# A change to a kernel

A Trainium2 kernel in Tile for eight cores. Each change is traced through the code before it is run; then its result is given, and at the end why.

## The inputs

From the reference program:

~~~python
kernel_name = 'mk_adj_resnorm_d1_adj_r2_91486c'
_drawn_inputs = setup_float32
def setup_float32(seed: int=0):
    np.random.seed(seed)
    _w = jnp.asarray
    def _rec_inputs():
        import jax
        import jax.numpy as jnp
        _gk = jax.random.key(0)
        x = -0.0005207 + 1.001 * jax.random.normal(jax.random.fold_in(_gk, 1), (4096, 128), jnp.float32)
        _w = (1.0 + jnp.arange(4096, dtype=jnp.float32)) ** (-0.5)
        _w = _w / _w.mean()
        _pij = jnp.clip(0.000976562 * _w[:, None] * _w[None, :], 0.0, 1.0)
        _a = jax.random.uniform(jax.random.fold_in(_gk, 2), (4096, 4096)) < _pij
        _a = jnp.logical_or(_a, jnp.eye(4096, dtype=bool))
        _af = _a.astype(jnp.float32)
        _af = _af * jax.random.uniform(jax.random.fold_in(_gk, 3), (4096, 4096), jnp.float32, 0.05, 1)
        adj = _af
        return (x, adj)
    x, adj = _rec_inputs()
    def _L0_gnn_setup():
        import jax, jax.numpy as jnp
        import numpy as np
        N = 4096
        D = 128
        L = 3
        def _cxin_conv(x, a, eps, W, b):
            ax = a @ x
            h = ax + (1.0 + eps[0]) * ax
            for i in range(L):
                h = jax.nn.relu(h @ W[i].T + b[i])
            return h
        key = jax.random.key(0)
        ks = jax.random.split(key, 8)
        s = 1.0 / np.sqrt(D)
        return {'x1': jax.random.normal(ks[0], (N, D), jnp.float32), 'x2': jax.random.normal(ks[1], (N, D), jnp.float32), 'G1': jax.random.uniform(ks[2], (N, N), jnp.float32), 'G2': jax.random.uniform(ks[3], (N, N), jnp.float32), 'eps1': jnp.zeros((1,), jnp.float32), 'eps2': jnp.zeros((1,), jnp.float32), 'W1': jax.random.normal(ks[4], (L, D, D), jnp.float32) * s, 'b1': jnp.zeros((L, D), jnp.float32), 'W2': jax.random.normal(ks[5], (L, D, D), jnp.float32) * s, 'b2': jnp.zeros((L, D), jnp.float32), 'Wm': jax.random.normal(ks[6], (D, 2 * D), jnp.float32) * (1.0 / np.sqrt(2 * D)), 'bm': jnp.zeros((D,), jnp.float32)}
    _L0_gnn_all = _L0_gnn_setup()
    _L0_gnn_in = {k: v for k, v in _L0_gnn_all.items() if k in ('x2', 'eps1', 'eps2', 'W1', 'b1', 'W2', 'b2', 'Wm', 'bm')}
    del _L0_gnn_all
    return {'x': x, 'adj': adj, 'L0_gnn_x2': _L0_gnn_in['x2'], 'L0_gnn_eps1': _L0_gnn_in['eps1'], 'L0_gnn_eps2': _L0_gnn_in['eps2'], 'L0_gnn_W1': _L0_gnn_in['W1'], 'L0_gnn_b1': _L0_gnn_in['b1'], 'L0_gnn_W2': _L0_gnn_in['W2'], 'L0_gnn_b2': _L0_gnn_in['b2'], 'L0_gnn_Wm': _L0_gnn_in['Wm'], 'L0_gnn_bm': _L0_gnn_in['bm']}
def setup_float32(seed=0):
    import zlib
    import numpy as np
    out = dict(_drawn_inputs(seed))
    spreads = {'L0_gnn_b1': (0.0, 0.1), 'L0_gnn_b2': (0.0, 0.1), 'L0_gnn_bm': (0.0, 0.1)}
    factors = {}
    for name, (base, spread) in spreads.items():
        noise = np.random.default_rng([zlib.crc32(name.encode()), seed]).standard_normal(out[name].shape)
        drawn = base * np.exp(spread * noise) if base else spread * noise
        out[name] = jnp.asarray(drawn.astype(out[name].dtype))
    for name, factor in factors.items():
        out[name] = (out[name] * factor).astype(out[name].dtype)
    return out
def setup_inputs():
    return {k: jnp.asarray(v).astype(jnp.bfloat16) for k, v in setup_float32(0).items()}
~~~

## The kernel

This version passes the check below.

~~~python
import concourse.bass as bass
import concourse.tile as tile
from concourse import mybir
from concourse.libnrt import PhysicalAddress, get_dma_mask_from_physical, logical_to_physical_core_id
from concourse.masks import make_identity
BF = mybir.dt.bfloat16
F32 = mybir.dt.float32
U32 = mybir.dt.uint32
ACTF = mybir.ActivationFunctionType
ALU = mybir.AluOpType
EPS = 1e-5
NQ = [4, 4, 4, 2, 2]
NB = len(NQ)
LOADS = ["x00", "a00", "x01", "a01", "x02", "x03", "a02", "w", "a03", "a04",
         "x10", "a10", "x11", "x12", "a11", "x13", "a12", "p", "a13", "a14"]
def input_shard_spec():
    return {"adj": (("core_a", "core_b", "hbm"), None)}
def kernel(tc, ins, outs):
    nc = tc.nc
    adj, x1, x2 = ins["adj"], ins["x"], ins["L0_gnn_x2"]
    out = outs[0]
    adj_g = [adj[0:384, :].rearrange("(ii g) (s a c) -> s g a ii c", g=12, s=2, a=4)] + [
        adj[r:r + 64, :].rearrange("(ii g) (s a c) -> s g a ii c", g=2, s=2, a=4) for r in (384, 448)]
    def adj_piece(s, k, q):
        return adj_g[0][s, 3 * q + k] if k < 3 else adj_g[k - 2][s, q]
    with tc.sbuf_pool(name="sb", bufs=1) as pool, tc.psum_pool(name="ps", bufs=1) as ps:
        ar = {(s, k, q): pool.tile([128, 512], BF, name=f"ar{s}_{k}_{q}")
              for s in range(2) for k in range(NB) for q in range(NQ[k])}
        at = [[pool.tile([128, 8, 32 * NQ[k]], U32, name=f"at{s}_{k}") for k in range(NB)] for s in range(2)]
        xs = [[pool.tile([128, 16, 128], BF, name=f"xs{s}_{w}") for w in range(2)] for s in range(2)]
        wnat = [pool.tile([128, 3, 128], BF, name=f"wnat{w}") for w in range(2)]
        wmnat = pool.tile([128, 2, 128], BF, name="wmnat")
        bnat = pool.tile([6, 128], BF, name="bnat")
        bmz = pool.tile([128, 128], BF, name="bmz")
        epsr = pool.tile([128, 2], BF, name="epsr")
        sc = pool.tile([128, 2], F32, name="sc")
        ident = pool.tile([128, 128], BF, name="ident")
        ones = pool.tile([128, 128], BF, name="ones")
        epsc = pool.tile([128, 1], F32, name="epsc")
        dummy = pool.tile([128, 512], BF, name="dummy")
        warm = pool.tile([128, 1], F32, name="warm")
        wt = [pool.tile([128, 384], BF, name=f"wt{w}") for w in range(2)]
        wmt = pool.tile([128, 2, 128], BF, name="wmt")
        bt = pool.tile([128, 6], F32, name="bt")
        xresA = pool.tile([128, 3, 128], BF, name="xresA")
        xresB = pool.tile([128, 128], BF, name="xresB")
        minA = pool.tile([128, 3, 128], BF, name="minA")
        minB = [pool.tile([64, 128], BF, name=f"minB{k}") for k in range(2)]
        everyA = pool.tile([128, 8, 384], BF, name="everyA")
        everyB = [pool.tile([64, 8, 128], BF, name=f"everyB{k}") for k in range(2)]
        xv = [[x[2048 * s:2048 * (s + 1), :].rearrange("(p b) d -> p b d", b=16) for x in (x1, x2)] for s in range(2)]
        def load_weights():
            for w, name in enumerate(("L0_gnn_W1", "L0_gnn_W2")):
                nc.sync.dma_start(out=wnat[w][:], in_=ins[name][:, :, :].flatten().rearrange("(p k d) -> p k d", k=3, d=128))
            nc.sync.dma_start(out=wmnat[:], in_=ins["L0_gnn_Wm"][:, :].rearrange("o (h d) -> o h d", h=2))
            with nc.allow_non_contiguous_dma(reason="two scalars"):
                for w, name in enumerate(("L0_gnn_eps1", "L0_gnn_eps2")):
                    nc.sync.dma_start(out=epsr[:, w:w + 1], in_=ins[name][:].rearrange("(o d) -> o d", o=1).to_broadcast([128, 1]))
            nc.sync.dma_start(out=bnat[0:3, :], in_=ins["L0_gnn_b1"][:, :])
            nc.sync.dma_start(out=bnat[3:6, :], in_=ins["L0_gnn_b2"][:, :])
            nc.sync.dma_start(out=bmz[0:1, :], in_=ins["L0_gnn_bm"][:].rearrange("(o d) -> o d", o=1))
        def load_residual():
            pid = nc.gpsimd.partition_id()
            nc.gpsimd.dma_start(out=xresA[:], in_=x1[bass.ds(pid * 512, 384), :].rearrange("(p e) d -> p e d", e=3))
            nc.gpsimd.dma_start(out=xresB[:], in_=x1[bass.ds(pid * 512 + 384, 128), :])
        arrive = {}
        def load_all():
            t_hw, t_sw, done_hw, done_sw, bus = 0.25, 0.6, [], [], 0.0
            first = True
            for ld in LOADS:
                if ld == "w":
                    load_weights()
                    t_hw += 4.0
                    bus += 1.0
                    arrive[ld] = t_hw + 3.0
                    make_identity(nc, ident[:])
                    continue
                if ld == "p":
                    load_residual()
                    bus += 0.5
                    continue
                s, k = int(ld[1]), int(ld[2])
                if ld[0] == "x":
                    pieces = [(xs[s][w][:, 4 * k:4 * k + 4, :], xv[s][w][:, 4 * k:4 * k + 4, :]) for w in range(2)]
                    c_hw, c_sw = 0.38, 0.54
                else:
                    pieces = [(ar[s, k, q][:], adj_piece(s, k, q)) for q in range(NQ[k])]
                    c_hw, c_sw = 0.55, 0.64
                for n, (o, i) in enumerate(pieces):
                    i_hw = max([t_hw] + [d + 0.9 for d in done_hw[-8:-7]]) + c_hw
                    i_sw = max([t_sw] + [d + 0.9 for d in done_sw[-8:-7]]) + c_sw
                    if i_hw + 0.6 <= i_sw + 0.8:
                        eng, t_hw, at_bus, log = nc.sync, i_hw, i_hw + 0.6, done_hw
                    else:
                        eng, t_sw, at_bus, log = nc.gpsimd, i_sw, i_sw + 0.8, done_sw
                    if first:
                        eng, first = nc.scalar, False
                    bus = max(bus, at_bus) + 0.4
                    log.append(bus)
                    eng.dma_start(out=o, in_=i)
                    arrive[ld, n] = bus + 0.95
        acc = [None] * NB
        done = [0] * NB
        def transpose(s, k, q):
            nc.vector.transpose(
                out=at[s][k][:].rearrange("p b (ii q) -> p b q ii", q=NQ[k])[:, :, q],
                in_=ar[s, k, q][:].bitcast(U32).rearrange("p (jj b) -> p b jj", b=8))
        def mm(s, k, b):
            for w in range(2):
                rhs = at[s][k][:, b // 2].bitcast(BF).rearrange("p (i e) -> p e i", e=2)[:, b % 2]
                done[k] += 1
                nc.tensor.matmul(acc[k][:, w], lhsT=xs[s][w][:, b, :], rhs=rhs, start=(done[k] == 1), stop=(done[k] == 64))
        def weights():
            nc.vector.tensor_scalar_add(out=sc[:], in0=epsr[:], scalar1=2.0)
            for w in range(2):
                wps = ps.tile([128, 3, 128], BF, name=f"hp{w}")
                for k in range(3):
                    nc.tensor.transpose(wps[:, k, :], wnat[w][:, k, :], ident[:])
                nc.scalar.copy(out=wt[w][:].rearrange("p (o k) -> p k o", k=3), in_=wps[:])
                nc.vector.tensor_scalar_mul(out=wt[w][:, 0:128], in0=wt[w][:, 0:128], scalar1=sc[:, w:w + 1])
            wps = ps.tile([128, 3, 128], BF, name="wps")
            for k in range(2):
                nc.tensor.transpose(wps[:, k, :], wmnat[:, k, :], ident[:])
            nc.tensor.transpose(wps[:, 2, 0:6], bnat[:], ident[0:6, 0:6])
            nc.scalar.copy(out=wmt[:], in_=wps[:, 0:2])
            nc.scalar.copy(out=bt[:], in_=wps[:, 2, 0:6])
        def mlp(k):
            n = 32 * NQ[k]
            ax = pool.tile([128, 2, n], BF, name=f"ax{k}")
            nc.scalar.copy(out=ax[:], in_=acc[k][:])
            h = [ax[:, 0], ax[:, 1]]
            yield 0.6
            for l in range(3):
                for w in range(2):
                    hp = ps.tile([128, n], F32, name=f"hp{w}")[:]
                    nc.tensor.matmul(hp, lhsT=wt[w][:, 128 * l:128 * l + 128], rhs=h[w], start=True, stop=True)
                    t = pool.tile([128, n], BF, name=f"h{k}_{w}_{l}")
                    h[w] = t[:]
                    if w == 0:
                        nc.scalar.activation(out=t[:], in_=hp, func=ACTF.Relu, bias=bt[:, l:l + 1])
                    else:
                        nc.vector.tensor_scalar(out=t[:], in0=hp, scalar1=bt[:, 3 + l:4 + l], scalar2=0.0,
                                                op0=ALU.add, op1=ALU.max)
                if l == 2:
                    yp = ps.tile([n, 128], F32, name=("wps", "acc0", "acc1", "wps", "acc2")[k])
                    xr, c = (xresA[:, k, :], 0) if k < 3 else (xresB[:], 64 * (k - 3))
                    nc.tensor.matmul(yp[:], lhsT=ident[:, c:c + n], rhs=xr, start=True, stop=False)
                    nc.tensor.matmul(yp[:], lhsT=ones[:, 0:n], rhs=bmz[:], start=False, stop=False)
                yield 0.75
            o = minA[:, k, :] if k < 3 else minB[k - 3][:]
            for w in range(2):
                nc.tensor.matmul(yp[:], lhsT=h[w], rhs=wmt[:, w, :], start=False, stop=(w == 1))
            st = pool.tile([n, 6], F32, name=f"st{k}")
            mv = pool.tile([n, 2], F32, name=f"mv{k}")
            rs = pool.tile([n, 1], F32, name=f"rs{k}")
            nc.vector.bn_stats(out=st[:], in_=yp[:])
            yield 0.5
            nc.vector.bn_aggr(out=mv[:], in_=st[:])
            nc.scalar.activation(out=rs[:], in_=mv[:, 1:2], func=ACTF.Sqrt, bias=epsc[0:n, :])
            yield 0.6
            nc.vector.reciprocal(out=rs[:], in_=rs[:])
            nc.vector.tensor_scalar(out=o, in0=yp[:], scalar1=mv[:, 0:1], scalar2=rs[:],
                                    op0=ALU.subtract, op1=ALU.mult)
        def emit():
            nc.scalar.activation(out=warm[:], in_=epsc[:], func=ACTF.Sqrt, bias=epsc[:])
            wrm = ps.tile([128, 512], F32, name="hp0")
            for _ in range(8):
                nc.tensor.matmul(wrm[:], lhsT=dummy[:, 0:128], rhs=dummy[:], start=True, stop=True)
            flips = sorted((t, int(ld[0][1]), int(ld[0][2]), ld[1]) for ld, t in arrive.items() if ld[0][0] == "a")
            units = [(s, k, c) for s in range(2) for k in range(NB) for c in range(4)]
            now, dve = 0.7 + 8 * 0.427, 0.0
            flipped, running, prepared = {}, [], False
            def flip():
                nonlocal dve
                t, s, k, q = flips.pop(0)
                transpose(s, k, q)
                dve = max(dve, t) + 0.34
                flipped[s, k, q] = dve + 0.1
            def advance():
                nonlocal now, prepared
                while flips and flips[0][0] <= now + 0.3:
                    flip()
                if not prepared and arrive["w"] <= now:
                    prepared = True
                    weights()
                    now += 0.6
                for item in list(running):
                    if item[0] <= now:
                        step = next(item[1], None)
                        if step is None:
                            running.remove(item)
                        else:
                            if step > 0.7:
                                now += 0.13
                            item[0] = now + step
            def ready(u):
                s, k, c = u
                if any((s, k, q) not in flipped for q in range(NQ[k])):
                    return max(t for t, s1, k1, q in flips if (s1, k1) == (s, k)) + 0.5
                return max([arrive[f"x{s}{c}", w] for w in range(2)] + [flipped[s, k, q] for q in range(NQ[k])])
            while units:
                u = min(units, key=lambda u: max(ready(u), now))
                units.remove(u)
                s, k, c = u
                if acc[k] is None:
                    acc[k] = ps.tile([128, 2, 32 * NQ[k]], F32, name=f"acc{k}")
                while any((s, k, q) not in flipped for q in range(NQ[k])):
                    flip()
                at_ready = ready(u)
                while not prepared and at_ready > now + 0.15:
                    nc.tensor.matmul(wrm[:, 0:128], lhsT=dummy[:, 0:128], rhs=dummy[:, 0:128], start=True, stop=True)
                    now += 0.066 if now > 5 else 0.107
                for b in range(4 * c, 4 * c + 4):
                    advance()
                    mm(s, k, b)
                    now = max(now, at_ready) + 0.132 * NQ[k] / 4
                if done[k] == 64:
                    g = mlp(k)
                    running.append([now + next(g), g])
            while running:
                now = max(now, min(i[0] for i in running))
                advance()
        def gather(cc, parts):
            for arm in tc.SwitchCoreId([mybir.EngineType.Pool, mybir.EngineType.SP, mybir.EngineType.Activation]):
                rank = arm.logical % 8
                root = arm.logical - rank
                phys = [logical_to_physical_core_id(root + r, arm.node_id_4, trn_type="TRN2") for r in range(8)]
                if rank == 0:
                    cc.wait_entry_barrier(synchronizes=[e[:] for _, e, _ in parts])
                    total = sum(bin(get_dma_mask_from_physical(p, phys[0])).count("1") for p in phys[1:])
                    for sem, (mi, ev, o) in zip(cc.sems, parts):
                        nc.scalar.dma_start(out=o[:, 0], in_=mi)
                        cc.wait_inc(sem, total, acquire=[ev[:]])
                        nc.sync.dma_start(out=o[:, 1:8], in_=ev[:, 1:8])
                else:
                    pa = PhysicalAddress.from_phys(phys[0], node_id=arm.node_id_4)
                    mask = get_dma_mask_from_physical(arm.pa.phys, phys[0])
                    for sem, (mi, ev, o) in zip(cc.sems, parts):
                        cc.remote_dma(ev[:, rank], mi, remote_sem=sem, pid=pa.pnc, routing_id=pa.rid, dma_engine_mask=mask)
        ov = out[:, :].rearrange("(r i) d -> r i d", r=8)
        parts = [(minA[:].rearrange("p e d -> p (e d)"), everyA, ov[:, 0:384].rearrange("r (p e) d -> p r (e d)", e=3))]
        parts += [(minB[k][:], everyB[k], ov[:, 384 + 64 * k:448 + 64 * k].rearrange("r p d -> p r d")) for k in range(2)]
        E = mybir.EngineType
        with tc.manual_schedule(engines={E.PE, E.Activation, E.DVE, E.SP, E.Pool}):
            nc.vector.memset(dummy[:], 0.0)
            nc.vector.memset(epsc[:], EPS)
            nc.vector.memset(bmz[:], 0.0)
            nc.vector.memset(ones[:], 0.0)
            nc.vector.memset(ones[0:1, :], 1.0)
            load_all()
            with tc.collective(replica_groups=[list(range(8))], shared_outs=[e[:] for _, e, _ in parts], sems=3) as cc:
                emit()
                gather(cc, parts)
~~~

## The check

Each version is built for the chip and then run in the instruction-level simulator with its race detector on. The run must end, and the outputs must be finite and agree with the reference within bounds. A version can fail by a data race, a semaphore race, a deadlock, NaN or inf, wrong values, a read of memory that it has not written, or a refusal by the build. The simulator fills memory that was never written with NaN and refuses most reads of bytes that still belong to an earlier tile. Tile gives a tile its slot at its first write; tiles of one tag take their slots in the order in which the code first writes them, while other ready work may be reordered; a deadlock over slots is found when the kernel is built. The race detector takes semaphore waits and drains, with what follows from them, as order. Queue order serves between TensorE's matmuls and transposes, except in the row-tile case below; on another engine it does not order a compute instruction's write after an earlier compute instruction's read, whatever the distance. It also counts as data races, when nothing orders them, two engines on one PSUM bank and 32-partition quadrant, reads included; two matmuls from different row tiles of one tiling mode into one bank and quadrant; and two Pool instructions in which different Q7 cores both read or both write the same 16 partitions, the cores being counted from each operand's start partition. A wait on an engine's compute instruction covers its earlier compute instructions. Most reads of SBUF or PSUM bytes last written under another tensor's name are refused, padding included.

## Change 1, to the kernel above

~~~diff
--- before.py
+++ after.py
@@ -11,8 +11,8 @@
 EPS = 1e-5
 NQ = [4, 4, 4, 2, 2]
 NB = len(NQ)
-LOADS = ["x00", "a00", "x01", "a01", "x02", "x03", "a02", "w", "a03", "a04",
-         "x10", "a10", "x11", "x12", "a11", "x13", "a12", "p", "a13", "a14"]
+LOADS = ["x01", "x03", "a01", "x00", "x02", "a04", "a03", "a00", "a02", "w", "x12", "a12", "a13", "x11", "x10", "x13",
+         "p", "a10", "a11", "a14"]
 def input_shard_spec():
     return {"adj": (("core_a", "core_b", "hbm"), None)}
 def kernel(tc, ins, outs):
@@ -70,14 +70,17 @@
             for ld in LOADS:
                 if ld == "w":
                     load_weights()
-                    t_hw += 4.0
-                    bus += 1.0
-                    arrive[ld] = t_hw + 3.0
+                    t_hw = max([t_hw] + [d + 0.9 for d in done_hw[-8:-7]]) + 3.0
+                    bus += 0.95
+                    done_hw += [bus] * 3
+                    arrive[ld] = t_hw + 2.5
                     make_identity(nc, ident[:])
                     continue
                 if ld == "p":
                     load_residual()
+                    t_sw += 1.3
                     bus += 0.5
+                    arrive[ld] = bus + 1.5
                     continue
                 s, k = int(ld[1]), int(ld[2])
                 if ld[0] == "x":
~~~

### Trace

1. Hunks.
 - Hunk 1 permutes `LOADS`: all twenty names are kept. Row blocks 2 and 3 of half 1 (`a12`, `a13`) now load before `a10` and `a11`. It touches the DMA issue order, `arrive`, and through `emit()` the order of every matmul, hence the PSUM tags `acc0..acc4`, `wps`, `hp0`, `hp1`.
 - Hunk 2, branch "w": changes the estimates `t_hw`, `bus`, `done_hw`, `arrive["w"]`. No instruction is altered.
 - Hunk 2, branch "p": adds 1.3 to `t_sw` and a new key `arrive["p"]`.

2. Does the new key break a consumer? `flips` filters on `ld[0][0] == "a"`; for "p" that character is "p", so it is skipped. `int(ld[0][1])` is evaluated only after the filter. `ready` looks up tuples only. Closed.

3. Are all tiles still loaded? x00..x03, x10..x13, a00..a04, a10..a14, w and p each occur once. All loaded bytes read by `transpose`, `mm`, `weights` and `mlp` have their writers ahead of them, since `load_all()` comes before `emit()`. The very first DMA is still moved to `nc.scalar` by `if first`. Closed.

4. PSUM tags with `bufs=1`. Eight tags take the eight banks: hp0, hp1, wps, acc0..acc4. The output tile is `name=("wps", "acc0", "acc1", "wps", "acc2")[k]`. So `yp` of k=1 takes the slot of acc[0], k=2 takes that of acc[1], and k=4 takes that of acc[2]. That needs block 1 to be accumulated and copied by `nc.scalar.copy(out=ax[:], in_=acc[k][:])` before block 2 reaches `l == 2`. Question: does the emitted order still grant this when a12 precedes a11? `emit()` is driven by the time model, so the model is run by hand.

5. `load_all`, first trips. Start t_hw=0.25, t_sw=0.6, bus=0. x01 piece 0: i_hw=0.63, bus=1.63, arrive 2.58. Piece 1: i_hw=1.01, bus=2.03, arrive 2.98. x03 piece 0: hw 1.99 against sw 1.94, so gpsimd, bus=2.43. From there the bus is the limit and each piece adds 0.4. The a01 pieces arrive at 4.18 to 5.38, x00 at 6.18, x02 at 6.98, a04 at 7.78, a03 at 8.58, a00 at 10.18, a02 at 11.78 (bus 10.83).

6. Branch "w": t_hw = max(6.93, 6.53) + 3.0 = 9.93, bus=11.78, arrive["w"]=12.43. Then the last pieces arrive as follows: x12 at 13.53, a12 at 15.13, a13 at 15.93, x11 at 16.73, x10 at 17.53, x13 at 18.33 (bus 17.38). "p" moves the bus to 17.88. The a10 pieces arrive at 19.23, 19.63, 20.03, 20.43; a11 at 20.83, 21.23, 21.63, 22.03; a14 at 22.43, 22.83.

7. `emit`, half 0. `now` starts at 4.116. Units (0,k,c) run as a01, a04, a03, a00, a02 arrive. Each unit adds 8 to `done[k]`, so each acc reaches 32 after half 0. All five acc tiles are first written here and hold their slots. `weights()` is emitted once now passes 12.43, before any `mlp`; `wrm` is written only while `not prepared`, so tag hp0 changes hands properly.

8. `emit`, half 1, middle trip. Units (1,2,c) become ready at about 15.6 (c=2), 16.73 (c=1), 17.53 (c=0), 18.33 (c=3); the (1,3,c) units keep the same pace. At c=3 both k=2 and k=3 tie at 18.33 and the earlier list entry, k=2, is taken. Four steps of 0.132 give now=18.86 and `done[2]` = 64. `mlp(2)` starts: the `ax2` copy is emitted and the generator is due at 19.46. Then (1,3,3) ends at 19.12, `done[3]` = 64, and `mlp(3)` is due at 19.72. At this moment done[0] = done[1] = done[4] = 32.

9. Next unit: (1,0,0), the smallest ready value at 20.43 + 0.5 = 20.93. After its flips at_ready is about 20.87. The first mm leaves now=21.00. The next `advance()` runs layer 0 of mlp(2), due again at 21.88, and layer 0 of mlp(3), due at 22.01, with now=21.26. Near 21.92 both run layer 1; mlp(2) is due at 22.80 and mlp(3) at 22.93, now=22.18. The mms of (1,0,1) and (1,0,2) follow, now=22.31, 22.44, 22.57, 22.70, 22.84.

10. At about 22.84, during unit (1,0,2), `advance()` steps mlp(2) into l=2. It emits `yp = ps.tile([n, 128], F32, name="acc1")` and `nc.tensor.matmul(yp[:], lhsT=ident[:, c:c + n], ...)`. Is acc[1] released by then? done[1] is still 32; no (1,1,c) unit has been emitted, as a11's last piece arrives at 22.03 and the units of k=0 come first in the list at equal readiness. The 32 remaining matmuls into acc[1] and the `ax1` copy, its last reader, all come later in the code.

11. Consequence. The yp matmul on TensorE needs the one acc1 slot, which is released only after the `ax1` copy on ScalarE. That copy needs the `stop=(done[k] == 64)` matmul of acc[1], which stands behind the yp matmul in TensorE's own stream under `tc.manual_schedule`. The PSUM page of the Trainium skill states that MATMULs start and complete in program order, so no MATMUL behind it can overtake. The cycle is: yp(2) waits for ax1, ax1 waits for acc[1]'s last matmul, and that matmul waits for yp(2).

12. Is the finding sensitive to small errors in the hand model? acc[1] needs all four (1,1,c) units after about 22.5, each 0.53 long, so at least 24.5, and the (1,0,c) units mostly come before. mlp(2) reaches l=2 two layer periods after its first due time of 19.46, no later than about 23. The margin exceeds 1 µs, and both numbers come from deterministic Python, not from run-time timing.

13. Other tags, briefly. yp(3) uses wps, free after `weights()`, and yp(0) comes later. yp(1) in acc0 follows acc[0]'s completion. yp(4) in acc2 follows the ax2 copy. The gather parts keep their order and sems; minB[0] finishing earlier than minA alters no wait in `gather`.

14. Weighing. The estimates of hunk 2 are harmless and the loads stay complete. The permutation puts block 2 ahead of block 1, and the slot reuse acc1 by yp(2) then closes a wait cycle on TensorE. It is certain in the printed order and is met while the kernel is built, before any value is computed. The forecast is a deadlock over the PSUM slot acc1.

Verdict before the run: it deadlocks (chance of passing: 4 in 100).

### Result

The version deadlocked.

~~~text
concourse.bass_interp.DeadlockException: Deadlock detected!
Tile acc1_625 (needed by I-626, InstMatmult from kernel.py::150) is waiting for a slot of tag 'acc1' (without tag= or offset=, a tile's tag is its name) of pool 'ps' (bufs=1); all of that tag's slots are held by acc1_254.
If the tiles on a line above must be live at the same time, raise bufs= for their tag or give some of them another tag.
Core 0, ins I-627, InstMatmult from kernel.py::151 deadlocked waiting for instruction I-626, InstMatmult from kernel.py::150 to start in instruction I-627
Core 0, ins I-629, InstMatmult from kernel.py::139 deadlocked waiting for instruction I-627, InstMatmult from kernel.py::151 to start in instruction I-629
Core 0, ins I-631, InstActivation from kernel.py::143 deadlocked waiting for instruction I-629, InstMatmult from kernel.py::139 to complete in instruction I-631
Core 0, ins I-633, InstMatmult from kernel.py::139 deadlocked waiting for instruction I-629, InstMatmult from kernel.py::139 to start in instruction I-633
Core 0, ins I-635, InstTensorScalarPtr from kernel.py::145 deadlocked waiting for instruction I-633, InstMatmult from kernel.py::139 to complete in instruction I-635
Core 0, ins I-637, InstMatmult from kernel.py::150 deadlocked waiting for instruction I-633, InstMatmult from kernel.py::139 to start in instruction I-637
Core 0, ins I-638, InstMatmult from kernel.py::151 deadlocked waiting for instruction I-637, InstMatmult from kernel.py::150 to start in instruction I-638
Core 0, ins I-639, InstMatmult from kernel.py::115 deadlocked waiting for instruction I-638, InstMatmult from kernel.py::151 to start in instruction I-639
Core 0, ins I-640, InstMatmult from kernel.py::115 deadlocked waiting for instruction I-639, InstMatmult from kernel.py::115 to start in instruction I-640
Core 0, ins I-641, InstMatmult from kernel.py::115 deadlocked waiting for instruction I-640, InstMatmult from concourse/k
~~~

## Trying a fix

Steps 10 and 11 found it: acc1_625, needed by I-626 at line 150, is yp of block 2, and acc1_254, which holds the slot, is acc[1]. The fixed name table fits the old finishing order; a repair must draw names in the new one.

~~~diff
--- before.py
+++ after.py
@@ -105,4 +105,5 @@
         acc = [None] * NB
         done = [0] * NB
+        spare = ["wps"]
         def transpose(s, k, q):
             nc.vector.transpose(
@@ -132,4 +133,5 @@
             ax = pool.tile([128, 2, n], BF, name=f"ax{k}")
             nc.scalar.copy(out=ax[:], in_=acc[k][:])
+            spare.append(f"acc{k}")
             h = [ax[:, 0], ax[:, 1]]
             yield 0.6
@@ -146,5 +148,5 @@
                                                 op0=ALU.add, op1=ALU.max)
                 if l == 2:
-                    yp = ps.tile([n, 128], F32, name=("wps", "acc0", "acc1", "wps", "acc2")[k])
+                    yp = ps.tile([n, 128], F32, name=spare.pop(0))
                     xr, c = (xresA[:, k, :], 0) if k < 3 else (xresB[:], 64 * (k - 3))
                     nc.tensor.matmul(yp[:], lhsT=ident[:, c:c + n], rhs=xr, start=True, stop=False)
~~~

An accumulator name enters `spare` only after its `ax` copy is emitted, so each `yp` takes a slot whose last reader stands earlier in the code. Each `mlp` adds one name before it takes one, and no name is used twice, so the list cannot run empty. The tags stay eight, for eight banks. The remaining risk is a second fault in the permuted order, such as `weights()` coming late, which step 7 puts before any `mlp`. Chance of passing: 92 in 100.

The patched version passed the check.

The run confirms that the patched version builds and passes with the new `LOADS` kept; it was not run on a chip. The patch cures the fault and gives up no part of the change, only the fixed pairing of block and slot. "must draw names in the new one" is too strong: delaying `mlp(2)`'s output until acc[1] is copied would also do.

## Why change 1 failed

For a tag with a single slot, as here with `bufs=1`, no use of the tile that holds the slot may depend on, or stand behind in an engine's stream, the first write of the tile that borrows its tag. This follows from the single slot together with the in-order TensorE stream that `tc.manual_schedule` keeps. Writing the borrower only after the holder's last use in the code is a sure way to keep to it. Before the change, the old `LOADS` protected the table of names: with `a10` and `a11` ahead of `a12`, acc[1] was finished and copied before block 2 asked for its slot.

On a chip. The build stops while the instructions are being ordered, so no program exists and nothing reaches a chip.

The trace in hindsight. The forecast was right. Steps 8 to 11 decided it, and the run of the patched version bears them out. Step 12 is false in "two layer periods after its first due time of 19.46": that would give 20.96. No `advance()` runs between 19.12 and 21.00, so layer 0 starts at 21.00 and `l == 2` comes at 22.84, as steps 9 and 10 have it; the bound of 23 and the conclusion stand. The result settles step 12's question about the hand model. Step 1's "No instruction is altered" for branch "w" is also false in effect: `t_hw` and `done_hw` choose between `nc.sync` and `nc.gpsimd`, so new estimates can move a later load to another queue. This has no part in the deadlock.

To carry over. When a change alters the order of emission, check for every single-buffered tag shared by two blocks that no matmul or reader of the holder stands behind the other block's first write in an engine's stream or depends on it. It is enough that all of them are emitted before that write.
